# A change to a kernel

A Trainium2 kernel in raw Bass. Each change is traced through the code before it is run; then its result is given, and at the end why.

## The inputs

From the reference program:

~~~python
kernel_name = 'mk_conv_seq_d2_conv_nchw128_r2_e094ff'
~~~

The reference program's inputs, by name, type and shape:

~~~text
x: float32 [32, 64, 56, 56]
L0_conv_w1: float32 [64, 64, 3, 3]
L0_conv_gamma1: float32 [64]
L0_conv_beta1: float32 [64]
L0_conv_w2: float32 [64, 64, 3, 3]
L0_conv_gamma2: float32 [64]
L0_conv_beta2: float32 [64]
L1_conv_a: float32 [64]
L1_conv_b: float32 [64]
L1_conv_alpha_table: float32 [32, 8]
L1_conv_mix: float32 [64, 8]
L1_conv_id_gain: float32 [64]
L1_conv_bias: float32 [64]
~~~

## The kernel

This version passes the check below. Parts that the changes do not touch are left out, as marked.

~~~python
from contextlib import ExitStack
import concourse.bass as bass
from concourse import mybir
F32 = mybir.dt.float32
F16 = mybir.dt.float16
BF16 = mybir.dt.bfloat16
I32 = mybir.dt.int32
U16 = mybir.dt.uint16
ALU = mybir.AluOpType
ACT = mybir.ActivationFunctionType
AX = mybir.AxisListType
N, C, H, W = 32, 64, 56, 56
P = 2 * C
PAIRS = N // 2
PX = H * W
HP, WP = H + 2, W + 2
TAPS = 9
ROWS = 8
TILE = ROWS * W
TILES = H // ROWS
EARLY_TILES = 3
EARLY = EARLY_TILES * ROWS + 1
BANK = 512
EPS = 1e-5
SPLIT = 64.0
K = 32
R = 8
CHUNK = PX // 2
CHUNKS = 2 * PAIRS
SUB = CHUNK // 4
QUADS = 4
TABLES = 5
STEPS = 16
CENTRES = STEPS + 1
T_ABS, T_CUBE, T_SQ, T_LIN, T_VAL = range(TABLES)
SIGN_QUADS = (1, 2, 3)
VECTOR_QUADS = (0,)
GROUP = 32
BUFS = 4
SHIFT = 192.0
POINT = 2.0 ** 25
TOP = 33 * POINT - 128
WIDEN = 256.0
# ... lines 44 to 46 left out
def wait_past(eng, sem, count):
    if not isinstance(count, int) or count > 0:
        eng.wait_ge(sem, count)
def in_front(eng, value):
    number = value if not hasattr(value, "offset") else value.offset * 4
    if not isinstance(number, int):
        eng.to_reg(number)
    return value
def convolutions(nc, sem, keep, wts, par_dram, mix_t, alpha_t, x, y1, y2):
    with ExitStack() as ctx:
        def sb(name, shape, dt=F32):
            return ctx.enter_context(nc.sbuf_tensor(name, shape, dt))
        xin = [sb(f"xin{b}", [P, PX]) for b in range(2)]
        split = [[sb(f"split{b}{i}", [P, HP * WP], F16) for i in range(2)] for b in range(2)]
        yout = [sb(f"yout{b}", [P, PX]) for b in range(2)]
        stats = sb("stats", [P, PAIRS * TILES, 6])
        mv = sb("mv", [P, 2])
        mean2 = sb("mean2", [P, 2])
        tmp = sb("tmp", [P, 8])
# ... lines 66 to 68 left out
        row_scale = sb("row_scale", [P, 2])
        mix_sb = sb("mix_sb", [R, P])
        mix_by_group = sb("mix_by_group", [R, 2, P])
        alpha_sb = sb("alpha_sb", [R, K])
        ident4 = sb("ident4", [P, GROUP])
        ctl = sb("ctl", [P, 3, K + 4])
# ... lines 75 to 83 left out
        dhi16 = sb("dhi16", [P, 2, TABLES, QUADS], F16)
        dhi = sb("dhi", [P, 2, TABLES, QUADS])
        dlo = sb("dlo", [P, 2, TABLES, QUADS])
        acc = ctx.enter_context(nc.psum_tensor("acc", [P, TILES, BANK], F32))
        ps_small = ctx.enter_context(nc.psum_tensor("ps_small", [P, BANK], F32))
        par, cst, avg, thr = keep["par"], keep["cst"], keep["avg"], keep["thr"]
        w_loaded = [sem(f"w_loaded{n}") for n in range(2)]
        small_loaded = sem("small_loaded")
        loaded = [sem(f"x_loaded{b}") for b in range(2)]
        stored = [sem(f"y_stored{b}") for b in range(2)]
        early_loaded = sem("early_x_loaded")
        early_normed = sem("early_normed")
        early_hi = sem("early_hi_done")
        early_lo = sem("early_lo_done")
        w_chain = sem("w_chain")
        w_ready = sem("first_weights_ready")
        second_weights_ready = sem("second_weights_ready")
        pool_chain = sem("pool_chain")
        averaging_ready = sem("averaging_ready")
        table_ready = sem("table_ready")
        steps_ready = sem("steps_ready")
        chain = sem("table_chain")
        borders_clear = sem("borders_clear")
        normed = sem("normed")
        hi_done = sem("hi_done")
        lo_done = sem("lo_done")
        tile_done = sem("tile_done")
        evacuated = sem("evacuated")
        counted = sem("counted")
        tail = sem("bn_chain")
        stats_ready = sem("stats_ready")
        mean_ready = sem("mean_ready")
# ... lines 116 to 120 left out
        half_rounds = PAIRS // 2
        x_first = x[0]
        def inner(t, first, end):
            return t[:, :].rearrange("p (h w) -> p h w", h=HP)[:, 1 + first:1 + end, 1:W + 1]
        def rows(t, first, end):
            return t[:, :].rearrange("p (h w) -> p h w", h=H)[:, first:end, :]
        def pieces(g, conv):
            if isinstance(g, int) and g == conv * PAIRS:
                return ((True, 0, EARLY), (False, EARLY, H))
            return ((False, 0, H),)
        def rounds(eng, conv, body):
            first, last = conv * half_rounds, (conv + 1) * half_rounds - 1
            body(first, first)
            with eng.Fori(first + 1, last) as i:
                body(i, None)
            body(last, last)
        def is_last(n):
            return n in (half_rounds - 1, 2 * half_rounds - 1)
        @block.sync
        def _(sp):
            sp.dma_start(xin[0][:, 0:EARLY * W], x[0][:, 0:EARLY * W]).then_inc(early_loaded, 16)
            for half in range(2):
                sp.dma_start(raw[0][half * C:(half + 1) * C, :], wts[0]).then_inc(w_loaded[0], 16)
            sp.dma_start(xin[0][:, EARLY * W:PX], x[0][:, EARLY * W:PX]).then_inc(loaded[0], 16)
            sp.dma_start(xin[1][:, :], x[1]).then_inc(loaded[1], 16)
            for half in range(2):
                sp.dma_start(raw[1][half * C:(half + 1) * C, :], wts[1]).then_inc(w_loaded[1], 16)
                sp.dma_start(par[half * C:(half + 1) * C, :], par_dram).then_inc(small_loaded, 16)
                sp.dma_start(mix_sb[:, half * C:(half + 1) * C], mix_t).then_inc(small_loaded, 16)
                for g in range(4):
                    sp.dma_start(mix_by_group[:, half, g * GROUP:(g + 1) * GROUP],
                                 mix_t[:, half * GROUP:(half + 1) * GROUP]).then_inc(small_loaded, 16)
            sp.dma_start(alpha_sb[:, :], alpha_t).then_inc(small_loaded, 16)
            def body(i, n, src, dst, base):
                if n == 2 * half_rounds - 1:
                    sp.wait_ge(stored[0], 16 * (half_rounds + 1))
                    for half in range(2):
                        px = slice(half * CHUNK, (half + 1) * CHUNK)
                        sp.dma_start(keep["zbuf"][half][:, :], y2[0][:, px]).then_inc(keep["y_loaded"][half], 16)
                        sp.dma_start(keep["lin"][half][:, :], x_first[:, px]).then_inc(keep["x_loaded"][half], 16)
                for b in range(2):
                    g = 2 * i + b
                    if not is_last(n):
                        following = in_front(sp, src[g + 2 - base])
                        sp.wait_ge(lo_done, 2 * g + 2)
                        sp.dma_start(xin[b][:, :], following).then_inc(loaded[b], 16)
                    place = in_front(sp, dst[g - base])
                    sp.wait_ge(evacuated, 2 * g + 2)
                    sp.dma_start(place, yout[b][:, :]).then_inc(stored[b], 16)
                    if n == half_rounds - 1:
                        sp.wait_ge(lo_done, 2 * g + 2)
                        sp.wait_ge(stored[b], 16)
                        sp.dma_start(xin[b][:, :], y1[b]).then_inc(loaded[b], 16)
            rounds(sp, 0, lambda i, n: body(i, n, x, y1, 0))
            for b in range(2):
                sp.wait_ge(stored[b], 16 * half_rounds)
            rounds(sp, 1, lambda i, n: body(i, n, y1, y2, PAIRS))
            for b in range(2):
                sp.wait_ge(stored[b], 32 * half_rounds)
        @block.gpsimd
        def _(pool):
            done = [0]
            def link(ins):
                done[0] += 1
                ins.then_inc(pool_chain, 1)
                pool.wait_ge(pool_chain, done[0])
            link(pool.memset(avg[:, :], 0.0))
            for base in (0, -C, C):
                link(pool.affine_select(out=avg[:, :], in_=avg[:, :], compare_op=ALU.not_equal, fill=0.5,
                                        base=base, pattern=[[-1, P]], channel_multiplier=1))
            pool.memset(tmp[:, 7:8], 0.0).then_inc(averaging_ready, 1)
            link(pool.memset(ident4[:, :], 0.0))
            for g in range(4):
                link(pool.affine_select(out=ident4[:, :], in_=ident4[:, :], compare_op=ALU.not_equal, fill=1.0,
                                        base=-g * GROUP, pattern=[[-1, GROUP]], channel_multiplier=1))
            link(pool.memset(cst[:, CELL_B:CELL_B + 1], SHIFT - 0.5 + 2.0 ** -10))
            for q in range(QUADS):
                for g in range(4):
                    above = SHIFT + 1 + 2 * (4 * q + g)
                    link(pool.memset(thr[g * GROUP:(g + 1) * GROUP, q:q + 1],
                                     0.5 - above if q in SIGN_QUADS else above))
            pool.wait_ge(w_loaded[1], 32)
            link(pool.tensor_scalar(below[1][:, :], raw[1][:, :], 0.0, None, ALU.is_lt))
            link(pool.tensor_scalar(signs[1][:, :], raw[1][:, :], 0.0, None, ALU.is_gt))
            link(pool.tensor_tensor(signs[1][:, :], signs[1][:, :], below[1][:, :], ALU.subtract))
            pool.wait_ge(w_ready, 2)
            for part in range(2):
                pool.tensor_scalar(keep["w"][1][part][:, :], signs[1][:, :], row_scale[:, part:part + 1],
                                   None, ALU.mult).then_inc(second_weights_ready, 1)
            pool.wait_ge(steps_ready, 1)
            for t in range(TABLES):
                for half in range(2):
                    for q in range(QUADS):
                        for part, d in enumerate((dhi, dlo)):
                            link(pool.tensor_scalar(keep["diag"][part][:, half, t, q, :], ident4[:, :],
                                                    d[:, half, t, q:q + 1], None, ALU.mult))
        @block.scalar
        def _(act):
            def hi_parts(g, b, i, conv):
                if not (isinstance(g, int) and g < 2):
                    act.wait_ge(tile_done, TILES * (g - 1))
                for early, first, end in pieces(g, conv):
                    if early and conv == 0:
                        act.wait_ge(early_loaded, 16)
                    else:
                        act.wait_ge(loaded[b], 16 * i + 16)
                    if conv == 1:
                        act.activation(rows(xin[b], first, end), rows(xin[b], first, end), ACT.Relu,
                                       bias=cst[:, BN1_B:BN1_B + 1],
                                       scale=cst[:, BN1_S:BN1_S + 1]).then_inc(early_normed if early else normed, 1)
                        if early:
                            act.wait_ge(early_normed, 1)
                        else:
                            act.wait_ge(normed, g + 1 - PAIRS)
                    for img in range(2):
                        half = slice(img * C, (img + 1) * C)
                        act.activation(inner(split[b][img], first, end)[half], rows(xin[b], first, end)[half],
                                       ACT.Identity, scale=1.0 / SPLIT).then_inc(early_hi if early else hi_done, 1)
            def evacuate(g, b, i):
                wait_past(act, stored[b], 16 * i)
                wait_past(act, counted, TILES * (g - 1))
                for part, (lo, hi) in enumerate(((0, 4), (4, TILES))):
                    act.wait_ge(tile_done, TILES * g + hi)
                    act.activation(yout[b][:, lo * TILE:hi * TILE].rearrange("p (t x) -> p t x", x=TILE),
                                   acc[:, lo:hi, 0:TILE], ACT.Copy).then_inc(evacuated, 1)
            def convolve(conv):
                start = conv * half_rounds
                hi_parts(2 * start, 0, start, conv)
                def body(i, n):
                    hi_parts(2 * i + 1, 1, i, conv)
                    evacuate(2 * i, 0, i)
                    if not is_last(n):
                        hi_parts(2 * i + 2, 0, i + 1, conv)
                    evacuate(2 * i + 1, 1, i)
                rounds(act, conv, body)
                act.wait_ge(var_ready, conv + 1)
                act.activation(tmp[:, 2:3], tmp[:, 1:2], ACT.Sqrt).then_inc(root_ready, 1)
                act.wait_ge(bn_ready, conv + 1)
                if conv == 1:
                    act.wait_ge(spline_ready, 1)
            act.wait_ge(w_chain, 4)
            act.activation(tmp[:, 5:6], row_scale[:, 0:1], ACT.Identity)
            convolve(0)
            convolve(1)
        @block.vector
        def _(dve):
            count = {w_chain: 0, chain: 0, tail: 0}
            def link(ins, of):
                count[of] += 1
                ins.then_inc(of, 1)
                dve.wait_ge(of, count[of])
            for part in range(2):
                link(dve.memset(row_scale[part * C:(part + 1) * C, part:part + 1], SPLIT), w_chain)
                link(dve.memset(row_scale[part * C:(part + 1) * C, 1 - part:2 - part], 1.0), w_chain)
            for t in (*split[0], *split[1]):
                image = t[:, :].rearrange("p (h w) -> p h w", h=HP)
                dve.memset(image[:, 0:HP:HP - 1, :], 0.0).then_inc(borders_clear, 1)
                dve.memset(image[:, 1:H + 1, 0:WP:WP - 1], 0.0).then_inc(borders_clear, 1)
            dve.wait_ge(w_loaded[0], 32)
            link(dve.tensor_scalar(below[0][:, :], raw[0][:, :], 0.0, None, ALU.is_lt), w_chain)
            link(dve.scalar_tensor_tensor(out=signs[0][:, :], in0=raw[0][:, :], scalar=0.0, in1=below[0][:, :],
                                          op0=ALU.is_gt, op1=ALU.subtract), w_chain)
            for part in range(2):
                dve.tensor_scalar(keep["w"][0][part][:, :], signs[0][:, :], row_scale[:, part:part + 1],
                                  None, ALU.mult).then_inc(w_ready, 1)
            def lo_parts(g, b, conv):
                for early, first, end in pieces(g, conv):
                    for img in range(2):
                        if early:
                            dve.wait_ge(early_hi, 2 * conv + img + 1)
                        else:
                            dve.wait_ge(hi_done, 2 * g + img + 1)
                        half = slice(img * C, (img + 1) * C)
                        other = slice((1 - img) * C, (2 - img) * C)
                        dve.scalar_tensor_tensor(out=inner(split[b][img], first, end)[other],
                                                 in0=inner(split[b][img], first, end)[half], scalar=-SPLIT,
                                                 in1=rows(xin[b], first, end)[half], op0=ALU.mult,
                                                 op1=ALU.add).then_inc(early_lo if early else lo_done, 1)
            def take_stats(g, b, base):
                for t in range(TILES):
                    dve.wait_ge(evacuated, 2 * g + 1 + (t >= 4))
                    dve.bn_stats(stats[:, bass.ds(TILES * (g - base) + t, 1), :],
                                 yout[b][:, t * TILE:(t + 1) * TILE]).then_inc(counted, 1)
            def tables():
                def col(c):
                    return cst[:, c:c + 1]
                def odd(first):
                    return ctl[:, :, first:first + 2 * CENTRES - 1:2]
                dve.wait_ge(table_ready, 1)
                link(dve.tensor_copy(ctl[:, :, 2:K + 2], ps_small[:, 0:3 * K].rearrange("p (l k) -> p l k", l=3)),
                     chain)
                for to, at in ((0, 2), (1, 2), (K + 2, K + 1), (K + 3, K + 1)):
                    link(dve.tensor_copy(ctl[:, :, to:to + 1], ctl[:, :, at:at + 1]), chain)
                link(dve.tensor_reduce(amax[:, :], ctl[:, :, :], AX.X, ALU.max, apply_absolute_value=True), chain)
# ... lines 315 to 345 left out
                link(dve.tensor_tensor(keep["first"][:, :], coef[:, 0, :, 0], halves[:, :], ALU.add), chain)
# ... lines 347 to 365 left out
            def spline_constants():
                def col(c):
                    return cst[:, c:c + 1]
# ... lines 369 to 376 left out
                first = keep["first"][:, T_VAL:T_VAL + 1]
                dve.tensor_tensor(first, first, t, ALU.add).then_inc(spline_ready, 1)
                dve.wait_ge(spline_ready, 1)
            def norm(conv, s, gamma):
                dve.wait_ge(counted, (conv + 1) * PAIRS * TILES)
                dve.bn_aggr(mv[:, :], stats[:, :, :]).then_inc(stats_ready, 1)
                dve.wait_ge(mean_ready, conv + 1)
                link(dve.tensor_copy(mean2[:, :], ps_small[:, 128:130]), tail)
                link(dve.tensor_tensor(tmp[:, 0:1], mv[:, 0:1], mean2[:, 0:1], ALU.subtract), tail)
                link(dve.tensor_tensor(tmp[:, 0:1], tmp[:, 0:1], tmp[:, 0:1], ALU.mult), tail)
                link(dve.tensor_scalar(tmp[:, 0:1], tmp[:, 0:1], EPS, None, ALU.add), tail)
                dve.tensor_tensor(tmp[:, 1:2], tmp[:, 0:1], mean2[:, 1:2], ALU.add).then_inc(var_ready, 1)
                dve.wait_ge(root_ready, conv + 1)
                root, r, t = tmp[:, 2:3], tmp[:, 3:4], tmp[:, 4:5]
# ... lines 391 to 399 left out
            for conv, (s, gamma) in enumerate(((BN1_S, GAMMA1), (BN2_S, GAMMA2))):
                base = conv * PAIRS
                lo_parts(base, 0, conv)
                def body(i, n):
                    lo_parts(2 * i + 1, 1, conv)
                    take_stats(2 * i, 0, base)
                    if not is_last(n):
                        lo_parts(2 * i + 2, 0, conv)
                    take_stats(2 * i + 1, 1, base)
                    if n == 0:
                        tables()
                rounds(dve, conv, body)
                norm(conv, s, gamma)
            spline_constants()
        @block.tensor
        def _(pe):
            def conv_pair(g, b, weights, conv):
                apart = len(pieces(g, conv)) > 1
                if apart:
                    pe.wait_ge(early_lo, 2 * conv + 2)
                else:
                    pe.wait_ge(lo_done, 2 * g + 2)
                for t in range(TILES):
                    if apart and t == EARLY_TILES:
                        pe.wait_ge(lo_done, 2 * g + 2)
                    wait_past(pe, evacuated, 2 * (g - 1) + 1 + (t >= 4))
                    for tap in range(TAPS):
                        dy, dx = divmod(tap, 3)
                        for img in range(2):
                            src_rows = split[b][img][:, :].rearrange("p (h w) -> p h w", h=HP)
                            mm = pe.matmul(acc[img * C:(img + 1) * C, t, 0:TILE],
                                           weights[img][:, tap * C:(tap + 1) * C],
                                           src_rows[:, t * ROWS + dy:t * ROWS + dy + ROWS, dx:dx + W],
                                           start=(tap == 0), stop=(tap == TAPS - 1))
                    mm.then_inc(tile_done, 1)
            pe.wait_ge(w_ready, 2)
            pe.wait_ge(borders_clear, 8)
            for conv in range(2):
                def body(i, n):
                    for b in range(2):
                        conv_pair(2 * i + b, b, keep["w"][conv], conv)
                    if n == 0:
                        pe.wait_ge(small_loaded, 13 * 16)
                        for l, mix in enumerate((mix_sb[:, :], mix_by_group[:, 0, :], mix_by_group[:, 1, :])):
                            mm = pe.matmul(ps_small[:, l * K:(l + 1) * K], mix, alpha_sb[:, :], start=True, stop=True)
                        mm.then_inc(table_ready, 1)
                rounds(pe, conv, body)
                pe.wait_ge(stats_ready, conv + 1)
                if conv == 0:
                    pe.wait_ge(averaging_ready, 1)
                    pe.wait_ge(second_weights_ready, 2)
                pe.matmul(ps_small[:, 128:130], avg[:, :], mv[:, :], start=True, stop=True).then_inc(mean_ready, 1)
def spline(nc, sem, keep, y2, x, out):
    with ExitStack() as ctx:
        def sb(name, shape, dt=F32):
            return ctx.enter_context(nc.sbuf_tensor(name, shape, dt))
        place, lin = keep["zbuf"], keep["lin"]
# ... lines 457 to 462 left out
        tab = [ctx.enter_context(nc.psum_tensor(f"tab{s}", [P, 4, BANK], F32)) for s in range(2)]
        cst, par, thr, first = keep["cst"], keep["par"], keep["thr"], keep["first"]
        y_loaded, x_loaded = keep["y_loaded"], keep["x_loaded"]
        copied = [sem(f"cell_copied{b}") for b in range(2)]
        stored = [sem(f"out_stored{b}") for b in range(BUFS)]
# ... lines 468 to 476 left out
        table_ready = sem("table_summed")
# ... lines 478 to 483 left out
        def cc(c):
            return cst[:, c:c + 1]
        def quarters(t):
            return t[:, :].rearrange("p (q x) -> p q x", q=4)
        def summed(i, b, t):
            return tab[(b + t) % 2][:, :, 0:SUB]
        def rounds(eng, body):
            def four(i, n):
                for b in range(BUFS):
                    body(i, b, n)
            last = CHUNKS // BUFS - 1
            four(0, 0)
            with eng.Fori(1, last) as i:
                four(i, None)
            four(last, last)
        def exists(n, b):
            return n is None or 0 <= BUFS * n + b < CHUNKS
        @block.sync
        def _(sp):
            def part(t, i, b):
                return in_front(sp, t[2 * i + b // 2][:, (b % 2) * CHUNK:(b % 2 + 1) * CHUNK])
            def load(i, b):
                c = BUFS * i + b
                ysrc = part(y2, i, b)
                xsrc = part(x, i, b)
                before, free = in_front(sp, c - 1), in_front(sp, 16 * (i + b // BUFS))
                wait_past(sp, offset_ready, before)
                wait_past(sp, cell_ready, before)
                sp.dma_start(place[b % 2][:, :], ysrc).then_inc(y_loaded[b % 2], 16)
                wait_past(sp, stored[b % BUFS], free)
                sp.dma_start(lin[b % BUFS][:, :], xsrc).then_inc(x_loaded[b % BUFS], 16)
            def spread(i, b):
                c = BUFS * i + b
                made, used = in_front(sp, c + 1), in_front(sp, len(VECTOR_QUADS) * (c - 1))
                used_signs = in_front(sp, len(SIGN_QUADS) * (c - 1))
                sp.wait_ge(cell_ready, made)
                wait_past(sp, mask_ready, used)
                wait_past(sp, sign_mask_ready, used_signs)
                for g in range(4):
                    for j in range(4):
                        sp.dma_start(cell4[b % 2][g * GROUP:(g + 1) * GROUP, j, :],
                                     cell[b % 2][j * GROUP:(j + 1) * GROUP, :]).then_inc(copied[b % 2], 16)
            def store(i, b):
                dst = part(out, i, b)
                made = in_front(sp, BUFS * i + b + 1)
                sp.wait_ge(whole, made)
                sp.dma_start(dst, lin[b % BUFS][:, :]).then_inc(stored[b % BUFS], 16)
            spread(0, 0)
            load(0, 2)
            spread(0, 1)
            def body(i, b, n):
                if exists(n, b - 1):
                    store(i, b - 1)
                if exists(n, b + 3):
                    load(i, b + 3)
                if exists(n, b + 2):
                    spread(i, b + 2)
            rounds(sp, body)
            store(CHUNKS // BUFS - 1, BUFS - 1)
            for b in range(BUFS):
                sp.wait_ge(stored[b], 16 * (CHUNKS // BUFS))
        @block.scalar
        def _(act):
            def position(i, b):
                act.wait_ge(sum_ready, BUFS * i + b + 1)
                act.activation(place[b % 2][:, :], lin[b % BUFS][:, :], ACT.Identity, bias=cc(U_B),
                               scale=cc(U_S)).then_inc(place_ready, 1)
            def cells(i, b):
                act.wait_ge(fixed_ready, BUFS * i + b + 1)
                wait_past(act, copied[b % 2], 256 * (2 * i + b // 2))
                upper = place[b % 2][:, :].bitcast(U16)[:, 1:2 * CHUNK:2]
                act.activation(cell[b % 2][:, :], upper, ACT.Identity, bias=cc(CELL_B),
                               scale=2.0 ** -9).then_inc(cell_ready, 1)
            def sides(i, b):
                c = BUFS * i + b
                act.wait_ge(offset_ready, c + 1)
                wait_past(act, cubes_ready, c)
                act.activation(side[:, :], offset[b % 2][:, :], ACT.Abs, scale=1 / POINT).then_inc(side_ready, 1)
            def sign_mask(i, b, q):
                act.wait_ge(copied[b % 2], 256 * (2 * i + b // 2 + 1))
                wait_past(act, table_ready, TABLES * (BUFS * i + b - 1))
                act.activation(mask[b % 2][q][:, :, :], cell4[b % 2][:, :, :], ACT.Sign,
                               bias=thr[:, q:q + 1]).then_inc(sign_mask_ready, 1)
            position(0, 0)
            position(0, 1)
            cells(0, 0)
            sign_mask(0, 0, SIGN_QUADS[0])
            sign_mask(0, 0, SIGN_QUADS[1])
            cells(0, 1)
            sign_mask(0, 0, SIGN_QUADS[2])
            sides(0, 0)
            def body(i, b, n):
                following, after = exists(n, b + 1), exists(n, b + 2)
                if following:
                    sign_mask(i, b + 1, SIGN_QUADS[0])
                if after:
                    position(i, b + 2)
                if following:
                    sign_mask(i, b + 1, SIGN_QUADS[1])
                if after:
                    cells(i, b + 2)
                if following:
                    sign_mask(i, b + 1, SIGN_QUADS[2])
                    sides(i, b + 1)
            rounds(act, body)
        @block.vector
        def _(dve):
            def total(i, b):
                dve.wait_ge(y_loaded[b % 2], 16 * (2 * i + b // 2 + 1))
                dve.wait_ge(x_loaded[b % BUFS], 16 * (i + b // BUFS + 1))
                dve.scalar_tensor_tensor(out=lin[b % BUFS][:, :], in0=place[b % 2][:, :], scalar=cc(BN2_S),
                                         in1=lin[b % BUFS][:, :], op0=ALU.mult, op1=ALU.add).then_inc(sum_ready, 1)
            def fixed(i, b):
                dve.wait_ge(place_ready, BUFS * i + b + 1)
                dve.tensor_scalar(place[b % 2][:, :].bitcast(I32), place[b % 2][:, :], cc(U_LO), cc(U_HI), ALU.max,
                                  ALU.min).then_inc(fixed_ready, 1)
# ... lines 600 to 610 left out
            def masks(i, b):
                dve.wait_ge(copied[b % 2], 256 * (2 * i + b // 2 + 1))
                wait_past(dve, table_ready, TABLES * (BUFS * i + b - 1))
                for q in VECTOR_QUADS:
                    dve.tensor_scalar(mask[b % 2][q][:, :, :], cell4[b % 2][:, :, :], thr[:, q:q + 1], None,
                                      ALU.is_ge).then_inc(mask_ready, 1)
            def base(t):
                return first[:, t:t + 1]
            def used(i, b, t):
                return TABLES * (BUFS * i + b) + t + 1
            def side_product(i, b):
                dve.wait_ge(side_ready, BUFS * i + b + 1)
                dve.wait_ge(table_ready, used(i, b, T_ABS))
                dve.scalar_tensor_tensor(out=quarters(side), in0=summed(i, b, T_ABS), scalar=base(T_ABS),
                                         in1=quarters(side), op0=ALU.add, op1=ALU.mult).then_inc(table_used, 1)
            def cube_product(i, b):
                dve.wait_ge(offset_ready, BUFS * i + b + 1)
                wait_past(dve, whole, BUFS * i + b)
                dve.wait_ge(table_ready, used(i, b, T_CUBE))
                dve.scalar_tensor_tensor(out=quarters(poly), in0=summed(i, b, T_CUBE), scalar=base(T_CUBE),
                                         in1=quarters(offset[b % 2]), op0=ALU.add, op1=ALU.mult).then_inc(table_used, 1)
            def both_cubes(i, b):
                dve.wait_ge(table_used, used(i, b, T_CUBE))
                dve.scalar_tensor_tensor(out=poly[:, :], in0=poly[:, :], scalar=1 / POINT, in1=side[:, :],
                                         op0=ALU.mult, op1=ALU.add).then_inc(cubes_ready, 1)
            def add_table(i, b, t, made):
                dve.wait_ge(made, BUFS * i + b + 1)
                dve.wait_ge(table_ready, used(i, b, t))
                dve.scalar_tensor_tensor(out=quarters(poly), in0=summed(i, b, t), scalar=base(t),
                                         in1=quarters(poly), op0=ALU.add, op1=ALU.add).then_inc(table_used, 1)
            def times_offset(i, b, t, done):
                dve.wait_ge(table_used, used(i, b, t))
                dve.scalar_tensor_tensor(out=poly[:, :], in0=offset[b % 2][:, :], scalar=1 / POINT, in1=poly[:, :],
                                         op0=ALU.mult, op1=ALU.mult).then_inc(done, 1)
# ... lines 645 to 657 left out
            def body(i, b, n):
                previous, following, after = exists(n, b - 1), exists(n, b + 1), exists(n, b + 2)
                if previous:
                    add_table(i, b - 1, T_VAL, slope_ready)
                if after:
                    total(i, b + 2)
                if previous:
                    finish(i, b - 1)
                side_product(i, b)
                if after:
                    fixed(i, b + 2)
                    linear(i, b + 2)
                if following:
                    offsets(i, b + 1)
                cube_product(i, b)
                if following:
                    masks(i, b + 1)
                both_cubes(i, b)
                add_table(i, b, T_SQ, cubes_ready)
                times_offset(i, b, T_SQ, square_ready)
                add_table(i, b, T_LIN, square_ready)
                times_offset(i, b, T_LIN, slope_ready)
# ... lines 680 to 684 left out
        def _(pe):
            def table(i, b, t):
                c = BUFS * i + b
                wait_past(pe, table_used, TABLES * c + t - 1)
                for q in range(QUADS):
                    if t == 0 and q in SIGN_QUADS:
                        pe.wait_ge(sign_mask_ready, len(SIGN_QUADS) * c + SIGN_QUADS.index(q) + 1)
                    elif t == 0:
                        pe.wait_ge(mask_ready, len(VECTOR_QUADS) * c + VECTOR_QUADS.index(q) + 1)
                    for sub in range(4):
                        for part in range(2):
                            for j in range(4):
                                mm = pe.matmul(tab[(b + t) % 2][j * GROUP:(j + 1) * GROUP, sub, 0:SUB],
                                               keep["diag"][part][:, j % 2, t, q, :],
                                               mask[b % 2][q][:, j, sub * SUB:(sub + 1) * SUB],
                                               start=(q == 0 and part == 0),
                                               stop=(q == QUADS - 1 and part == 1))
                mm.then_inc(table_ready, 1)
            def body(i, b, n):
                for t in range(TABLES):
                    table(i, b, t)
            rounds(pe, body)
def build(nc, x, w1, w2, par_dram, mix_t, alpha_t, out):
    y1 = nc.dram_tensor("y1_scratch", (PAIRS, P, PX), F32).ap()
    y2 = nc.dram_tensor("y2_scratch", (PAIRS, P, PX), F32).ap()
    x_pairs = x.rearrange("(j a) c h w -> j (a c) (h w)", a=2)
    out_pairs = out.rearrange("(j a) c h w -> j (a c) (h w)", a=2)
    with ExitStack() as ctx:
        def sb(name, shape, dt=F32):
            return ctx.enter_context(nc.sbuf_tensor(name, shape, dt))
        def sem(name):
            return ctx.enter_context(nc.semaphore(name))
# ... lines 717 to 719 left out
            "avg": sb("avg", [P, P]),
            "thr": sb("thr", [P, QUADS]),
            "first": sb("first", [P, TABLES]),
# ... lines 723 to 731 left out
def kernel(x, L0_conv_w1, L0_conv_gamma1, L0_conv_beta1, L0_conv_w2, L0_conv_gamma2, L0_conv_beta2,
# ... lines 733 to 746 left out
    args = [nc.dram_tensor("in_" + name, a.shape, F32, kind="ExternalInput").ap() for name, a in arrays.items()]
    out = nc.dram_tensor("out", (N, C, H, W), F32, kind="ExternalOutput").ap()
# ... lines 749 to 752 left out
~~~

## The check

Each version is built for the chip and then run in the instruction-level simulator with its race detector on. The run must end, and the outputs must be finite and agree with the reference within bounds. A version can fail by a data race, a semaphore race, a deadlock, NaN or inf, wrong values, a read of memory that it has not written, or a refusal by the build. The simulator fills memory that was never written with NaN and refuses most reads of bytes that still belong to an earlier tile.

## Change 1, to the kernel above

~~~diff
--- before.py
+++ after.py
@@ -15,11 +15,15 @@
 PX = H * W
 HP, WP = H + 2, W + 2
 TAPS = 9
-ROWS = 8
+ROWS = 7
 TILE = ROWS * W
-TILES = H // ROWS
-EARLY_TILES = 3
-EARLY = EARLY_TILES * ROWS + 1
+TILES = 4
+BANDS = 2
+BAND = H // BANDS
+EARLY_TILES = 2
+EARLY_ROWS = ((0, 15), (27, 43))
+LATE_ROWS = ((15, 27), (43, H))
+COUNTS = 2 * TILES
 BANK = 512
 EPS = 1e-5
 SPLIT = 64.0
@@ -57,9 +61,9 @@
         def sb(name, shape, dt=F32):
             return ctx.enter_context(nc.sbuf_tensor(name, shape, dt))
         xin = [sb(f"xin{b}", [P, PX]) for b in range(2)]
-        split = [[sb(f"split{b}{i}", [P, HP * WP], F16) for i in range(2)] for b in range(2)]
+        split = [[sb(f"split{b}{part}", [P, HP * WP], F16) for part in range(2)] for b in range(2)]
         yout = [sb(f"yout{b}", [P, PX]) for b in range(2)]
-        stats = sb("stats", [P, PAIRS * TILES, 6])
+        stats = sb("stats", [P, PAIRS * COUNTS, 6])
         mv = sb("mv", [P, 2])
         mean2 = sb("mean2", [P, 2])
         tmp = sb("tmp", [P, 8])
@@ -84,14 +88,15 @@
         dhi16 = sb("dhi16", [P, 2, TABLES, QUADS], F16)
         dhi = sb("dhi", [P, 2, TABLES, QUADS])
         dlo = sb("dlo", [P, 2, TABLES, QUADS])
-        acc = ctx.enter_context(nc.psum_tensor("acc", [P, TILES, BANK], F32))
-        ps_small = ctx.enter_context(nc.psum_tensor("ps_small", [P, BANK], F32))
+        acc = ctx.enter_context(nc.psum_tensor("acc", [P, 2 * TILES, BANK], F32))
+        ps_small = acc[:, 2 * TILES - 1, TILE:BANK]
         par, cst, avg, thr = keep["par"], keep["cst"], keep["avg"], keep["thr"]
         w_loaded = [sem(f"w_loaded{n}") for n in range(2)]
         small_loaded = sem("small_loaded")
         loaded = [sem(f"x_loaded{b}") for b in range(2)]
         stored = [sem(f"y_stored{b}") for b in range(2)]
         early_loaded = sem("early_x_loaded")
+        late_loaded = sem("late_x_loaded")
         early_normed = sem("early_normed")
         early_hi = sem("early_hi_done")
         early_lo = sem("early_lo_done")
@@ -101,6 +106,7 @@
         pool_chain = sem("pool_chain")
         averaging_ready = sem("averaging_ready")
         table_ready = sem("table_ready")
+        table_copied = sem("table_copied")
         steps_ready = sem("steps_ready")
         chain = sem("table_chain")
         borders_clear = sem("borders_clear")
@@ -126,8 +132,14 @@
             return t[:, :].rearrange("p (h w) -> p h w", h=H)[:, first:end, :]
         def pieces(g, conv):
             if isinstance(g, int) and g == conv * PAIRS:
-                return ((True, 0, EARLY), (False, EARLY, H))
-            return ((False, 0, H),)
+                return [(True, first, end) for first, end in EARLY_ROWS] + [(False, first, end) for first, end in LATE_ROWS]
+            return [(False, 0, H)]
+        def parts_of(g, conv):
+            return len(pieces(g, conv)) // 2 or 1
+        def late(g, conv):
+            return g + 1 + (conv + 1)
+        def by_band(t):
+            return t[:, :].rearrange("p (r x) -> p r x", r=2)
         def rounds(eng, conv, body):
             first, last = conv * half_rounds, (conv + 1) * half_rounds - 1
             body(first, first)
@@ -138,10 +150,12 @@
             return n in (half_rounds - 1, 2 * half_rounds - 1)
         @block.sync
         def _(sp):
-            sp.dma_start(xin[0][:, 0:EARLY * W], x[0][:, 0:EARLY * W]).then_inc(early_loaded, 16)
+            for first, end in EARLY_ROWS:
+                sp.dma_start(xin[0][:, first * W:end * W], x[0][:, first * W:end * W]).then_inc(early_loaded, 16)
             for half in range(2):
                 sp.dma_start(raw[0][half * C:(half + 1) * C, :], wts[0]).then_inc(w_loaded[0], 16)
-            sp.dma_start(xin[0][:, EARLY * W:PX], x[0][:, EARLY * W:PX]).then_inc(loaded[0], 16)
+            for first, end in LATE_ROWS:
+                sp.dma_start(xin[0][:, first * W:end * W], x[0][:, first * W:end * W]).then_inc(late_loaded, 16)
             sp.dma_start(xin[1][:, :], x[1]).then_inc(loaded[1], 16)
             for half in range(2):
                 sp.dma_start(raw[1][half * C:(half + 1) * C, :], wts[1]).then_inc(w_loaded[1], 16)
@@ -151,9 +165,10 @@
                     sp.dma_start(mix_by_group[:, half, g * GROUP:(g + 1) * GROUP],
                                  mix_t[:, half * GROUP:(half + 1) * GROUP]).then_inc(small_loaded, 16)
             sp.dma_start(alpha_sb[:, :], alpha_t).then_inc(small_loaded, 16)
-            def body(i, n, src, dst, base):
+            def body(i, n, src, dst, conv):
+                base = conv * PAIRS
                 if n == 2 * half_rounds - 1:
-                    sp.wait_ge(stored[0], 16 * (half_rounds + 1))
+                    sp.wait_ge(stored[0], 32 * (half_rounds + 1))
                     for half in range(2):
                         px = slice(half * CHUNK, (half + 1) * CHUNK)
                         sp.dma_start(keep["zbuf"][half][:, :], y2[0][:, px]).then_inc(keep["y_loaded"][half], 16)
@@ -162,21 +177,25 @@
                     g = 2 * i + b
                     if not is_last(n):
                         following = in_front(sp, src[g + 2 - base])
-                        sp.wait_ge(lo_done, 2 * g + 2)
+                        used = in_front(sp, late(g, conv))
+                        sp.wait_ge(lo_done, used)
                         sp.dma_start(xin[b][:, :], following).then_inc(loaded[b], 16)
-                    place = in_front(sp, dst[g - base])
-                    sp.wait_ge(evacuated, 2 * g + 2)
-                    sp.dma_start(place, yout[b][:, :]).then_inc(stored[b], 16)
+                    place = dst[g - base].rearrange("(a c) (h x) -> h c a x", a=2, h=BANDS)
+                    places = [in_front(sp, place[band]) for band in range(BANDS)]
+                    done = in_front(sp, 2 * g + 2)
+                    sp.wait_ge(evacuated, done)
+                    for band in range(BANDS):
+                        sp.dma_start(places[band], by_band(yout[b])[band * C:(band + 1) * C]).then_inc(stored[b], 16)
                     if n == half_rounds - 1:
-                        sp.wait_ge(lo_done, 2 * g + 2)
-                        sp.wait_ge(stored[b], 16)
+                        sp.wait_ge(lo_done, late(g, conv))
+                        sp.wait_ge(stored[b], 32)
                         sp.dma_start(xin[b][:, :], y1[b]).then_inc(loaded[b], 16)
             rounds(sp, 0, lambda i, n: body(i, n, x, y1, 0))
             for b in range(2):
-                sp.wait_ge(stored[b], 16 * half_rounds)
-            rounds(sp, 1, lambda i, n: body(i, n, y1, y2, PAIRS))
+                sp.wait_ge(stored[b], 32 * half_rounds)
+            rounds(sp, 1, lambda i, n: body(i, n, y1, y2, 1))
             for b in range(2):
-                sp.wait_ge(stored[b], 32 * half_rounds)
+                sp.wait_ge(stored[b], 64 * half_rounds)
         @block.gpsimd
         def _(pool):
             done = [0]
@@ -203,7 +222,6 @@
             link(pool.tensor_scalar(below[1][:, :], raw[1][:, :], 0.0, None, ALU.is_lt))
             link(pool.tensor_scalar(signs[1][:, :], raw[1][:, :], 0.0, None, ALU.is_gt))
             link(pool.tensor_tensor(signs[1][:, :], signs[1][:, :], below[1][:, :], ALU.subtract))
-            pool.wait_ge(w_ready, 2)
             for part in range(2):
                 pool.tensor_scalar(keep["w"][1][part][:, :], signs[1][:, :], row_scale[:, part:part + 1],
                                    None, ALU.mult).then_inc(second_weights_ready, 1)
@@ -221,28 +239,31 @@
                     act.wait_ge(tile_done, TILES * (g - 1))
                 for early, first, end in pieces(g, conv):
                     if early and conv == 0:
-                        act.wait_ge(early_loaded, 16)
+                        act.wait_ge(early_loaded, 32)
+                    elif isinstance(g, int) and g == 0:
+                        act.wait_ge(late_loaded, 32)
                     else:
-                        act.wait_ge(loaded[b], 16 * i + 16)
+                        act.wait_ge(loaded[b], 16 * i + 16 * b)
                     if conv == 1:
                         act.activation(rows(xin[b], first, end), rows(xin[b], first, end), ACT.Relu,
                                        bias=cst[:, BN1_B:BN1_B + 1],
                                        scale=cst[:, BN1_S:BN1_S + 1]).then_inc(early_normed if early else normed, 1)
                         if early:
-                            act.wait_ge(early_normed, 1)
+                            act.wait_ge(early_normed, 1 + EARLY_ROWS.index((first, end)))
+                        elif (first, end) in LATE_ROWS:
+                            act.wait_ge(normed, 1 + LATE_ROWS.index((first, end)))
                         else:
-                            act.wait_ge(normed, g + 1 - PAIRS)
-                    for img in range(2):
-                        half = slice(img * C, (img + 1) * C)
-                        act.activation(inner(split[b][img], first, end)[half], rows(xin[b], first, end)[half],
-                                       ACT.Identity, scale=1.0 / SPLIT).then_inc(early_hi if early else hi_done, 1)
+                            act.wait_ge(normed, g + 2 - PAIRS)
+                    act.activation(inner(split[b][0], first, end), rows(xin[b], first, end),
+                                   ACT.Identity, scale=1.0 / SPLIT).then_inc(early_hi if early else hi_done, 1)
             def evacuate(g, b, i):
-                wait_past(act, stored[b], 16 * i)
-                wait_past(act, counted, TILES * (g - 1))
-                for part, (lo, hi) in enumerate(((0, 4), (4, TILES))):
-                    act.wait_ge(tile_done, TILES * g + hi)
-                    act.activation(yout[b][:, lo * TILE:hi * TILE].rearrange("p (t x) -> p t x", x=TILE),
-                                   acc[:, lo:hi, 0:TILE], ACT.Copy).then_inc(evacuated, 1)
+                wait_past(act, stored[b], 32 * i)
+                wait_past(act, counted, COUNTS * (g - 1))
+                for part in range(2):
+                    act.wait_ge(tile_done, TILES * g + 2 * part + 2)
+                    act.activation(yout[b][:, :].rearrange("p (r k x) -> p k r x", r=2, k=TILES)[:, 2 * part:2 * part + 2],
+                                   acc[:, 4 * part:4 * part + 4, 0:TILE].rearrange("p (k r) x -> p k r x", r=2),
+                                   ACT.Copy).then_inc(evacuated, 1)
             def convolve(conv):
                 start = conv * half_rounds
                 hi_parts(2 * start, 0, start, conv)
@@ -258,7 +279,7 @@
                 act.wait_ge(bn_ready, conv + 1)
                 if conv == 1:
                     act.wait_ge(spline_ready, 1)
-            act.wait_ge(w_chain, 4)
+            act.wait_ge(w_chain, 1)
             act.activation(tmp[:, 5:6], row_scale[:, 0:1], ACT.Identity)
             convolve(0)
             convolve(1)
@@ -269,9 +290,8 @@
                 count[of] += 1
                 ins.then_inc(of, 1)
                 dve.wait_ge(of, count[of])
-            for part in range(2):
-                link(dve.memset(row_scale[part * C:(part + 1) * C, part:part + 1], SPLIT), w_chain)
-                link(dve.memset(row_scale[part * C:(part + 1) * C, 1 - part:2 - part], 1.0), w_chain)
+            for part, scale in enumerate((SPLIT, 1.0)):
+                link(dve.memset(row_scale[:, part:part + 1], scale), w_chain)
             for t in (*split[0], *split[1]):
                 image = t[:, :].rearrange("p (h w) -> p h w", h=HP)
                 dve.memset(image[:, 0:HP:HP - 1, :], 0.0).then_inc(borders_clear, 1)
@@ -285,30 +305,31 @@
                                   None, ALU.mult).then_inc(w_ready, 1)
             def lo_parts(g, b, conv):
                 for early, first, end in pieces(g, conv):
-                    for img in range(2):
-                        if early:
-                            dve.wait_ge(early_hi, 2 * conv + img + 1)
-                        else:
-                            dve.wait_ge(hi_done, 2 * g + img + 1)
-                        half = slice(img * C, (img + 1) * C)
-                        other = slice((1 - img) * C, (2 - img) * C)
-                        dve.scalar_tensor_tensor(out=inner(split[b][img], first, end)[other],
-                                                 in0=inner(split[b][img], first, end)[half], scalar=-SPLIT,
-                                                 in1=rows(xin[b], first, end)[half], op0=ALU.mult,
-                                                 op1=ALU.add).then_inc(early_lo if early else lo_done, 1)
+                    if early:
+                        dve.wait_ge(early_hi, 2 * conv + 1 + EARLY_ROWS.index((first, end)))
+                    elif (first, end) in LATE_ROWS:
+                        dve.wait_ge(hi_done, late(g, conv) - 1 + LATE_ROWS.index((first, end)))
+                    else:
+                        dve.wait_ge(hi_done, late(g, conv))
+                    dve.scalar_tensor_tensor(out=inner(split[b][1], first, end), in0=inner(split[b][0], first, end),
+                                             scalar=-SPLIT, in1=rows(xin[b], first, end), op0=ALU.mult,
+                                             op1=ALU.add).then_inc(early_lo if early else lo_done, 1)
             def take_stats(g, b, base):
-                for t in range(TILES):
-                    dve.wait_ge(evacuated, 2 * g + 1 + (t >= 4))
-                    dve.bn_stats(stats[:, bass.ds(TILES * (g - base) + t, 1), :],
-                                 yout[b][:, t * TILE:(t + 1) * TILE]).then_inc(counted, 1)
+                for t in range(COUNTS):
+                    part, r, k = t // 4, t // 2 % 2, t // 4 * 2 + t % 2
+                    dve.wait_ge(evacuated, 2 * g + 1 + part)
+                    own = slice((r * TILES + k) * TILE, (r * TILES + k + 1) * TILE)
+                    dve.bn_stats(stats[:, bass.ds(COUNTS * (g - base) + t, 1), :], yout[b][:, own]).then_inc(counted, 1)
+            def copy_table():
+                dve.wait_ge(table_ready, 1)
+                dve.tensor_copy(ctl[:, :, 2:K + 2],
+                                ps_small[:, 0:3 * K].rearrange("p (l k) -> p l k", l=3)).then_inc(table_copied, 1)
             def tables():
                 def col(c):
                     return cst[:, c:c + 1]
                 def odd(first):
                     return ctl[:, :, first:first + 2 * CENTRES - 1:2]
-                dve.wait_ge(table_ready, 1)
-                link(dve.tensor_copy(ctl[:, :, 2:K + 2], ps_small[:, 0:3 * K].rearrange("p (l k) -> p l k", l=3)),
-                     chain)
+                dve.wait_ge(table_copied, 1)
                 for to, at in ((0, 2), (1, 2), (K + 2, K + 1), (K + 3, K + 1)):
                     link(dve.tensor_copy(ctl[:, :, to:to + 1], ctl[:, :, at:at + 1]), chain)
                 link(dve.tensor_reduce(amax[:, :], ctl[:, :, :], AX.X, ALU.max, apply_absolute_value=True), chain)
@@ -378,10 +399,10 @@
                 dve.tensor_tensor(first, first, t, ALU.add).then_inc(spline_ready, 1)
                 dve.wait_ge(spline_ready, 1)
             def norm(conv, s, gamma):
-                dve.wait_ge(counted, (conv + 1) * PAIRS * TILES)
+                dve.wait_ge(counted, (conv + 1) * PAIRS * COUNTS)
                 dve.bn_aggr(mv[:, :], stats[:, :, :]).then_inc(stats_ready, 1)
                 dve.wait_ge(mean_ready, conv + 1)
-                link(dve.tensor_copy(mean2[:, :], ps_small[:, 128:130]), tail)
+                link(dve.tensor_copy(mean2[:, :], ps_small[:, 96:98]), tail)
                 link(dve.tensor_tensor(tmp[:, 0:1], mv[:, 0:1], mean2[:, 0:1], ALU.subtract), tail)
                 link(dve.tensor_tensor(tmp[:, 0:1], tmp[:, 0:1], tmp[:, 0:1], ALU.mult), tail)
                 link(dve.tensor_scalar(tmp[:, 0:1], tmp[:, 0:1], EPS, None, ALU.add), tail)
@@ -403,6 +424,8 @@
                 def body(i, n):
                     lo_parts(2 * i + 1, 1, conv)
                     take_stats(2 * i, 0, base)
+                    if n == 0:
+                        copy_table()
                     if not is_last(n):
                         lo_parts(2 * i + 2, 0, conv)
                     take_stats(2 * i + 1, 1, base)
@@ -413,24 +436,41 @@
             spline_constants()
         @block.tensor
         def _(pe):
+            def spline_tables():
+                pe.wait_ge(small_loaded, 13 * 16)
+                pe.wait_ge(evacuated, 2)
+                for l, mix in enumerate((mix_sb[:, :], mix_by_group[:, 0, :], mix_by_group[:, 1, :])):
+                    mm = pe.matmul(ps_small[:, l * K:(l + 1) * K], mix, alpha_sb[:, :], start=True, stop=True)
+                mm.then_inc(table_ready, 1)
             def conv_pair(g, b, weights, conv):
                 apart = len(pieces(g, conv)) > 1
                 if apart:
                     pe.wait_ge(early_lo, 2 * conv + 2)
                 else:
-                    pe.wait_ge(lo_done, 2 * g + 2)
-                for t in range(TILES):
-                    if apart and t == EARLY_TILES:
-                        pe.wait_ge(lo_done, 2 * g + 2)
-                    wait_past(pe, evacuated, 2 * (g - 1) + 1 + (t >= 4))
+                    pe.wait_ge(lo_done, late(g, conv))
+                with_tables = isinstance(g, int) and g == 1
+                for k in range(TILES):
+                    if apart and k == EARLY_TILES:
+                        pe.wait_ge(lo_done, late(g, conv))
+                    if with_tables and k == 1:
+                        spline_tables()
+                    if with_tables and k == TILES - 1:
+                        pe.wait_ge(table_copied, 1)
+                    wait_past(pe, evacuated, 2 * (g - 1) + 1 + (k >= 2))
+                    pe.wait_ge(w_ready, 2)
                     for tap in range(TAPS):
                         dy, dx = divmod(tap, 3)
-                        for img in range(2):
-                            src_rows = split[b][img][:, :].rearrange("p (h w) -> p h w", h=HP)
-                            mm = pe.matmul(acc[img * C:(img + 1) * C, t, 0:TILE],
-                                           weights[img][:, tap * C:(tap + 1) * C],
-                                           src_rows[:, t * ROWS + dy:t * ROWS + dy + ROWS, dx:dx + W],
-                                           start=(tap == 0), stop=(tap == TAPS - 1))
+                        for part in range(2):
+                            image = split[b][part][:, :].rearrange("p (h w) -> p h w", h=HP)
+                            for r in range(2):
+                                own = slice(r * C, (r + 1) * C)
+                                for band in range(BANDS):
+                                    first = band * BAND + k * ROWS + dy
+                                    mm = pe.matmul(acc[band * C:(band + 1) * C, 2 * k + r, 0:TILE],
+                                                   weights[part][own, tap * C:(tap + 1) * C],
+                                                   image[own, first:first + ROWS, dx:dx + W],
+                                                   start=(tap == 0 and part == 0),
+                                                   stop=(tap == TAPS - 1 and part == 1))
                     mm.then_inc(tile_done, 1)
             pe.wait_ge(w_ready, 2)
             pe.wait_ge(borders_clear, 8)
@@ -438,17 +478,12 @@
                 def body(i, n):
                     for b in range(2):
                         conv_pair(2 * i + b, b, keep["w"][conv], conv)
-                    if n == 0:
-                        pe.wait_ge(small_loaded, 13 * 16)
-                        for l, mix in enumerate((mix_sb[:, :], mix_by_group[:, 0, :], mix_by_group[:, 1, :])):
-                            mm = pe.matmul(ps_small[:, l * K:(l + 1) * K], mix, alpha_sb[:, :], start=True, stop=True)
-                        mm.then_inc(table_ready, 1)
                 rounds(pe, conv, body)
                 pe.wait_ge(stats_ready, conv + 1)
                 if conv == 0:
                     pe.wait_ge(averaging_ready, 1)
                     pe.wait_ge(second_weights_ready, 2)
-                pe.matmul(ps_small[:, 128:130], avg[:, :], mv[:, :], start=True, stop=True).then_inc(mean_ready, 1)
+                pe.matmul(ps_small[:, 96:98], avg[:, :], mv[:, :], start=True, stop=True).then_inc(mean_ready, 1)
 def spline(nc, sem, keep, y2, x, out):
     with ExitStack() as ctx:
         def sb(name, shape, dt=F32):
~~~

### Trace

1. Hunks in order.
 - Constants: ROWS 7, TILES 4, two 28-row bands, EARLY_ROWS, LATE_ROWS, COUNTS 8.
 - Allocation: `stats` grows to 128 records; `acc` takes 8 banks; `ps_small` becomes columns 392:512 of bank 7; `late_loaded` and `table_copied` are new.
 - `pieces`, `late` and `by_band`: new counts for `hi_done` and `lo_done`.
 - Sync: x[0] arrives in four DMAs, and each pair is stored by two DMAs (`stored` moves by 32).
 - Pool: `pool.wait_ge(w_ready, 2)` is deleted.
 - Scalar: one hi activation per piece into `split[b][0]`; new evacuation pattern; `w_chain` wait 4 becomes 1.
 - Vector: two full-height memsets of `row_scale`; lo goes into `split[b][1]`; eight `bn_stats` per pair; `copy_table`.
 - Tensor: K=64 matmuls over part, r and band; table matmuls move into pair 1; mean goes to columns 96:98.

2. Do the early rows cover k = 0, 1? Band 0 reads padded rows 0..15, which are image rows up to 14, inside (0,15). Band 1 reads padded rows 28..43, image 27..42, inside (27,43). For k = 2, 3 the late pieces supply 15..26 and 43..55, behind `pe.wait_ge(lo_done, late(g, conv))`. Coverage is complete.

3. Load counts. Pair 0 uses `early_loaded` 32 and `late_loaded` 32, the full sum of two DMAs each. Pair 1 waits `16*0 + 16*1` = 16, matching x[1]. Pair 2 waits 16 on `loaded[0]`, whose first increment is now its own load. Pair 16 waits 128: seven loads in conv 0 plus y1[0] make 8*16. Pair 17 waits 144: x[1], seven more, and y1[1]. These agree.

4. `late`. Pair 0 makes `hi_done` 1 and 2; `late(0,0)` = 2, with waits 1 and 2. Pair 1 gives 3, middle pair 7 gives 9, pair 15 gives 17. Conv 1 pair 16 gives 18 and 19, `late(16,1)` = 19; pair 17 gives 20; pair 31 gives 34. `lo_done` moves identically. `early_hi` gives 1, 2 then 3, 4, as `2 * conv + 1 + index` asks. `normed` for pair 17 is 3 = `g + 2 - PAIRS`. Consistent.

5. Is `split` overwritten while still being read? Scalar waits `tile_done` at `TILES*(g-1)` = 4(g-1), the end of pair g-2, before hi; Vector writes `split[b][1]` only after that hi. Both halves are protected.

6. PSUM groups. Output is `acc[band * C:..., 2 * k + r, 0:TILE]`, 392 of 512 columns, one bank. The two row tiles (r = 0, 1) take different banks, as the Trainium skill's PSUM page requires; the two bands take different partitions, hence different quadrants, of one bank. `start` fires once per bank and band, at tap 0 part 0. Arithmetic: hi x/64 times 64 plus lo times 1, with `row_scale` columns 64 and 1; each half of `raw` holds the same weights. The values are right.

7. Bank 7 sharing. Table matmuls at pair 1, k = 1 wait `evacuated` 2, so pair 0's read of bank 7 is over. k = 3 waits `table_copied`, so Vector's read is over before the convolution writes the bank again. Scalar's next read of the bank follows `tile_done` 8. The mean matmul waits `stats_ready`, which follows every evacuation, and conv 1 follows `norm` through `early_lo`. No conflict there.

8. Deadlock from that? Vector at `copy_table` needs `table_ready`, which needs only `lo_done` 3, `evacuated` 2, `small_loaded` and pair 1's k = 0. Scalar meanwhile needs `tile_done` 4 for pair 2's hi, and lo of pair 1 was issued before. PE then reaches k = 2 and, after the copy, k = 3. The cycle does not exist.

9. Evacuation and stores. Part 0 waits 4g+2 and reads banks 0..3; part 1 waits 4g+4 and reads banks 4..7. PE's refill of k < 2 waits `2*(g-1)+1`, of k >= 2 one more. `yout` is [band, c] by [r, k, x]; `place` is c, a, x with 1568 elements, matching `by_band`. The eight stats slices are t → (r, k) with part = t//4; all eight tiles appear once, and the count 8 per pair matches `COUNTS * (g - 1)`. Stores: 32 per pair, 256 after conv 0, 512 at the end; waits 32*i, 32*9 and 64*8 agree.

10. `row_scale` readers. The writer is Vector: `link(dve.memset(row_scale[:, part:part + 1], scale), w_chain)`. Scalar reads column 0 after `w_chain` 1, the memset of that column. Vector's own reads follow its links. Pool reads both columns in `pool.tensor_scalar(keep["w"][1][part][:, :], signs[1][:, :], row_scale[:, part:part + 1], ...)`. What puts this after the memsets? Formerly `pool.wait_ge(w_ready, 2)`, incremented by Vector after its `w_chain` waits. It is removed.

11. Could something else carry the order? Pool's earlier waits are `pool_chain`, raised by Pool alone, and `w_loaded[1]` 32. That semaphore is raised by Sync DMAs of `wts[1]`; before them Sync issues only DMAs, with no wait at all, so no Vector event is behind it. `steps_ready` comes after the read. The new `pe.wait_ge(w_ready, 2)` inside `conv_pair` binds PE only, and repeats its earlier wait. The Trainium skill's architecture overview says engines synchronize only through semaphores. So Vector's write and Pool's read of `row_scale` are unordered. The memsets probably finish microseconds earlier, so values may be right, but no wait establishes it.

12. Weighing. Counts, banks, values and progress close. One pair of accesses does not: memset of `row_scale` by Vector against the read by Pool. It is unordered on every schedule, and a race detector working from waits should report it early, before any output. Left-out lines could not plainly supply a Pool wait between those printed ones. The forecast is a data race on `row_scale`.

Verdict before the run: it fails with a data race (chance of passing: 8 in 100).

### Result

The version failed with a data race.

~~~text
RaceCondition: Single-core race (core 0)
READ(row_scale) without proper synchronization with prior op WRITE(row_scale) which is DVE instruction #1, but this READ is only synchronized with DVE instructions through #0.
Prior Instruction I-709 : DVE Memset out=[dt.float32@row_scale_set:[[2, 128], [1, 1]]] mode=Const constant=1115684864  update:S[w_chain]++1
Current Instruction I-319 :  PL TensorScalarPtr wait:S[pool_chain]>=29 out=[dt.float16@w1_0_set:[[576, 128], [1, 576]]] in=[dt.float32@w_signs1_set:[[576, 128], [1, 576]], dt.float32@row_scale_set:[[2, 128], [1, 1]]] op0=AluOpType.mult reverse0=False op1=AluOpType.bypass reverse1=False apply_transpose=False is_tensor_scalar_addr=False is_scalar_tensor_tensor=False is_tensor_tensor_scan=False negate_second_output=False  update:S[second_weights_ready]++1
~~~

## Why change 1 failed

Another version passed the same check. Against the failing version:

~~~diff
--- before.py
+++ after.py
@@ -107,6 +107,7 @@
         averaging_ready = sem("averaging_ready")
         table_ready = sem("table_ready")
         table_copied = sem("table_copied")
+        tile_begun = sem("tile_begun")
         steps_ready = sem("steps_ready")
         chain = sem("table_chain")
         borders_clear = sem("borders_clear")
@@ -222,6 +223,7 @@
             link(pool.tensor_scalar(below[1][:, :], raw[1][:, :], 0.0, None, ALU.is_lt))
             link(pool.tensor_scalar(signs[1][:, :], raw[1][:, :], 0.0, None, ALU.is_gt))
             link(pool.tensor_tensor(signs[1][:, :], signs[1][:, :], below[1][:, :], ALU.subtract))
+            pool.wait_ge(w_chain, 2)
             for part in range(2):
                 pool.tensor_scalar(keep["w"][1][part][:, :], signs[1][:, :], row_scale[:, part:part + 1],
                                    None, ALU.mult).then_inc(second_weights_ready, 1)
@@ -457,7 +459,7 @@
                     if with_tables and k == TILES - 1:
                         pe.wait_ge(table_copied, 1)
                     wait_past(pe, evacuated, 2 * (g - 1) + 1 + (k >= 2))
-                    pe.wait_ge(w_ready, 2)
+                    pe.sem_inc(tile_begun, 1)
                     for tap in range(TAPS):
                         dy, dx = divmod(tap, 3)
                         for part in range(2):
~~~

Pool reads `row_scale[:, part:part + 1]` to build `keep["w"][1]`, and the change deleted the only wait in front of it on a semaphore that Vector raises, `pool.wait_ge(w_ready, 2)`. In the passing kernel Vector raised `w_ready` only after its `w_chain` links on the memsets, so that wait carried the order.

Now Pool waits on `pool_chain`, which Pool alone raises, and on `w_loaded[1]`, raised by Sync DMAs issued with no wait before them. No Vector event stands behind either. The message names I-319 on Pool, waiting only on `S[pool_chain]>=29`, against I-709, a Vector memset. Its constant 1115684864 is the bit pattern of 64.0, `SPLIT`, so column 0 is meant. "Synchronized with DVE instructions through #0" says that no Vector memset is covered.

The repair's `pool.wait_ge(w_chain, 2)` covers both full-height memsets, which are the first two links. It cures the fault. The `tile_begun` lines and the dropped PE wait do not bear on it.

The rule comes from the architecture overview of the Trainium skill: engines synchronize only through semaphores, and unsynchronized access is a real hazard. A chip therefore has the same missing order, although the memsets are likely finished long before Pool reads (not run).

The trace in hindsight. The forecast was right. Steps 10 and 11 decided it: they quoted the Pool read, found the deleted wait and ruled out `pool_chain` and `w_loaded[1]` as carriers; the message names the same pair. The recounts hold: `loaded` 128 and 144, `late(16,1)` 19, `lo_done` 34 at pair 31, `stored` 256 and 512. That the memsets finish microseconds earlier was a guess in step 11 and is not run. The passing version keeps the counts, bank 7 sharing and evacuation that steps 2 to 9 closed, so its pass supports them in the simulator.

To carry over. When a change deletes a wait on an engine, list each operand that engine reads afterwards and who last writes it, and each operand it writes and who last reads or writes it, and find another semaphore that carries that earlier access's completion; here `row_scale` had none.
